# A change to a kernel

A Trainium2 kernel in raw Bass. Each change is traced through the code before it is run; then its result is given, and at the end why.

## The inputs

The reference program's inputs, by name, type and shape:

~~~text
L0_attn_a_hidden_states: float32 [2, 1024, 128]
L0_attn_a_Wq: float32 [128, 256]
L0_attn_a_Wk: float32 [128, 256]
L0_attn_a_Wv: float32 [128, 1024]
L0_attn_a_Wo: float32 [1024, 128]
L0_attn_b_rkv_w: float32 [768, 128]
L0_attn_b_out_w: float32 [128, 256]
L0_attn_b_time_decay: float32 [128]
L0_attn_b_time_first: float32 [128]
L0_attn_b_time_decay_rev: float32 [128]
L0_attn_b_time_first_rev: float32 [128]
L0_ffn_wqkv: float32 [2, 128, 1536]
L0_ffn_q_scale: float32 [2, 64]
L0_ffn_k_scale: float32 [2, 64]
L0_ffn_wo: float32 [2, 512, 128]
L0_ffn_ln_g: float32 [2, 128]
L0_ffn_ln_b: float32 [2, 128]
L0_ffn_w1: float32 [2, 128, 682]
L0_ffn_b1: float32 [2, 682]
L0_ffn_w2: float32 [2, 341, 128]
L0_ffn_b2: float32 [2, 128]
~~~

## The kernel

This version passes the check below. Parts that the changes do not touch are left out, as marked.

~~~python
import math
from contextlib import ExitStack
import numpy as np
import concourse.bass as bass
from concourse import mybir
B, N, D = 2, 1024, 128
P = 128
NT = N // P
TOK = B * N
CH = 512
NCH = TOK // CH
LN_EPS = 1e-5
AH, AF, AV = 16, 16, 64
HG = 4
# ... lines 15 to 22 stand in the diff
HC = [(c * P, min(P, HID - c * P)) for c in range(-(-HID // P))]
NG = DEPTH * NT
# ... lines 25 to 35 left out
GELU_SET = "gelu_and_others"
EXP_SET = "natural_log_exp_and_others"
# ... lines 38 to 47 stand in the diff
    none = np.full((WIN, WIN), NEG)
    mask = np.zeros((P, NT, P), np.float32)
    for t in range(NT):
        mask[:WIN, t] = np.concatenate([own, prev if t else none], axis=1)
        mask[WIN:, t] = np.concatenate([prev, own], axis=1)
    half = np.arange(0, DH, 2, dtype=np.float32)
# ... lines 54 to 59 left out
    scale = base[None, :].astype(np.float64) ** power[:, None].astype(np.float64)
    scale = np.concatenate([scale, scale], axis=-1)
# ... lines 62 to 67 left out
def build(nc, t_in, out):
    nc.disable_value_cache = True
    ctx = ExitStack()
    with ctx:
        def sem(name):
            return ctx.enter_context(nc.semaphore(name))
        def at_least(eng, s, value):
# ... lines 75 to 88 stand in the diff
        ln_inv = sb("ln_inv", [P, 2, CH])
        wqkv = sb("wqkv", [P, DEPTH, 3 * INNER])
        mask = sb("mask", [P, NT, P], BF16)
        rot = sb("rot", [P, DEPTH, 4, NT, DH])
        gains = sb("gains", [P, 2, DEPTH, DH])
        dram = nc.dram_tensor("parts_dram", [2, 3, AH * AF, TOK], BF16, kind="Internal").ap()
        ld_x, ld_const = sem("ld_x"), sem("ld_const")
        ld_tab, ld_qkv, tab_done = sem("ld_tab"), sem("ld_qkv"), sem("tab_done")
        set_up, x_turned, x_in = sem("set_up"), sem("x_turned"), sem("x_in")
# ... lines 98 to 100 left out
        st = sem("stored")
        def y0_chunk(c):
            b, h = divmod(c * CH, N)
            return y0[:, b, 1 + h:1 + h + CH]
# ... lines 105 to 138 left out
        def ln_vector(dve, n):
# ... lines 140 to 145 left out
            dve.wait_ge(ln_done, NCH * (n + 1))
        def normalise(n, eng):
            {nc.tensor: ln_tensor, nc.scalar: ln_scalar, nc.vector: ln_vector}[eng](eng, n)
        def add_stream(dve):
            for c in range(NCH):
                dve.tensor_tensor(x_chunk(c), x_chunk(c), y0_chunk(c), ALU.add).then_inc(ln_added, 1)
        y_done = sem("y_done")
# ... lines 153 to 159 stand in the diff
            for c in range(NCH):
                sp.dma_start(x_tok[:, 4 * c:4 * c + 4, :],
                             t_in["x"].rearrange("b (t p) d -> p (b t) d", p=P)[:, 4 * c:4 * c + 4, :])\
                    .then_inc(ld_x, 16)
                if c == 0:
                    sp.dma_start(square[:, :, :], t_in["square"]).then_inc(ld_const, 16)
                    sp.dma_start(identB[:, :], t_in["identB"]).then_inc(ld_const, 16)
                    sp.dma_start(cols[:, :], t_in["cols"]).then_inc(ld_const, 16)
# ... lines 168 to 181 left out
        def scale_tables(pool):
            pool.wait_ge(ld_tab, 16 * (3 + 2 * DEPTH))
            HF = DH // 2
# ... lines 185 to 190 left out
        def turn_input(pe):
            pe.wait_ge(ld_const, 48)
            pe.wait_ge(ld_x, 16 * NCH)
            for c in range(NCH):
                for k in range(4):
                    last = pe.transpose(ps[c][:, k * P:(k + 1) * P], x_tok[:, 4 * c + k, :], ident)
                last.then_inc(x_turned, 1)
        def copy_input(act):
            act.wait_ge(set_up, 4)
            for c in range(NCH):
                act.wait_ge(x_turned, c + 1)
                act.copy(x_chunk(c), ps[c][:, :]).then_inc(x_in, 1)
        with ExitStack() as s0:
# ... lines 204 to 210 stand in the diff
            ffn(nc, t_in, sb, ps, F, call, y0, y_done, ident, centre, mean, identB, eps_col, cols, at_least,
                wqkv, mask, rot, ld_tab, ld_qkv, tab_done,
                lambda eng: normalise(n, eng))
        run_ffn(0, 1)
        rwkv(nc, t_in, sb, sem, ps, xT, y0, cols, r_x,
             lambda eng: normalise(2, eng), lambda eng, c: eng.wait_ge(ln_done, 2 * NCH + c + 1))
        run_ffn(1, 3)
        store_out(nc, sb, sem, ps, out, xT, ident, st, add_stream,
                  lambda e, c: e.wait_ge(ln_added, NCH + c + 1))
def store_out(nc, sb, sem, ps, out, xT, ident, st, add_stream, x_ready):
    turned, copied = sem("out_turned"), sem("out_copied")
    with ExitStack() as stack:
        o_tok = sb("o_tok", [P, TOK // P, D], stack=stack)
        with nc.Block() as block:
            @block.tensor
            def _(pe):
                for c in range(NCH):
                    x_ready(pe, c)
                    for k in range(4):
                        b, t = divmod(4 * c + k, NT)
                        last = pe.transpose(ps[c][:, k * P:(k + 1) * P], xT[:, b, t * P:(t + 1) * P], ident)
# ... lines 232 to 245 left out
            def _(sp):
                for c in range(NCH):
                    sp.wait_ge((copied, copied2)[c % 2], c // 2 + 1)
# ... lines 249 to 311 stand in the diff
                    def put_out(c):
                        sp.wait_ge(p3_done, 4 * (c + 1))
                        for g in range(4):
                            sp.dma_start(parts[g // 2, :, (g % 2) * P:(g % 2 + 1) * P, c * CH:(c + 1) * CH]
# ... lines 316 to 318 left out
                    sp.dma_start(wqk[:, 0, :], t_in["a_wq"]).then_inc(ld_w, 16)
# ... lines 320 to 328 left out
                    sp.wait_ge(parts_out[0], 128)
                    sp.wait_ge(parts_out[1], 128)
# ... lines 331 to 358 stand in the diff
                        act.wait_ge(r1_done, u + 1)
                        act.copy(part[:, u % 4, 1, (u // 4) % 2, :], rest[:, u % 2, :]).then_inc(p2_done, 1)
                    start["copy_input"](act)
                    normalise(act)
                    for u in range(NQK):
# ... lines 364 to 377 stand in the diff
                        dve.wait_ge(p2_done, u + 1)
                        dve.tensor_tensor(part[:, u % 4, 2, (u // 4) % 2, :], rest[:, u % 2, :],
                                          part[:, u % 4, 1, (u // 4) % 2, :], ALU.subtract).then_inc(p3_done, 1)
                    normalise(dve)
# ... lines 382 to 589 stand in the diff
        p_turned p_out_lo p_out_hi pv_done o_out_0 o_out_1 wo_done mid_done h2_in centred squared var_done
        var_log var_inv normed affine hid_mm gelu_done hid_done w2_done""".split()
    return {n: sem("f_" + n) for n in names}
def ffn(nc, t_in, sb, ps, S, call, y0, y_done, ident, centre, mean, identB, eps_col, cols, at_least,
        wqkv, mask, rot, ld_tab, ld_qkv, tab_done, normalise):
    G0 = call * NG
    with ExitStack() as stack:
        def s(name, shape, dt=F32):
            return sb(f"{name}_{call}", shape, dt, stack)
        y1 = s("y1", [P, B, 1 + N])
        wo = s("wo", [P, INNER // P, D])
# ... lines 601 to 626 left out
        BP = B * P
# ... lines 628 to 632 left out
        turn_bank = ps[5:7]
# ... lines 634 to 651 left out
        def known(eng, value):
            return value if isinstance(value, int) else eng.snap(value)
# ... lines 654 to 667 left out
        with nc.Block() as block:
            @block.sync
            def _(sp):
                def load_wo(l):
                    sp.dma_start(wo[:, :, :], t_in["wo"][l].rearrange("(c p) n -> p c n", p=P))\
                        .then_inc(S["ld_wo"], 16)
                def load_w1(l):
                    sp.dma_start(w1[:, :], t_in["w1"][l]).then_inc(S["ld_w1"], 16)
                def load_w2(l):
                    full = HID // P
# ... lines 678 to 688 left out
                last = NT + 2
# ... lines 690 to 707 left out
            def _(pe):
                def stage(g, par, on1, on2, on3, on4):
# ... lines 710 to 717 left out
                    def project(b, parts=(0, 1, 2)):
# ... lines 719 to 722 left out
                        for k in parts:
                            bank = (*qk_bank, v_bank)[k]
# ... lines 725 to 730 left out
                            last = pe.matmul(bank[:, :], h[:, par, b, :],
# ... lines 732 to 735 left out
                    def similar(b):
# ... lines 737 to 746 left out
                        for hh in range(4):
                            o = hh * P
                            q, k_, kp = qT[:, par2, b, hh], kT[:, par2, b, hh], kT[:, 1 - par2, b, hh]
                            for half in range(2):
                                rows, bank = slice(half * DH, half * DH + DH), sim_bank[half]
# ... lines 752 to 780 left out
                    def attend(b, m, slot):
                        w(pe, "p_out_lo", 2 * m + b + 1)
                        mixed(pe, m, slot)
                        if b == 0:
                            w(pe, "mid_done", m)
                        else:
                            w(pe, "o_out_0", m + 1)
                            if on4:
                                at_least(pe, y_done, G0 + g4 + 1)
                        for pr in range(HEADS // 2):
                            if pr == HEADS // 4:
                                w(pe, "p_out_hi", 2 * m + b + 1)
                            for half, vals in enumerate((v_mix, v_nat)):
                                for sub in range(2):
                                    hd = 2 * pr + sub
                                    last = pe.matmul(
                                        m_bank[sub * DH:(sub + 1) * DH, pr * P + half * WIN:pr * P + (half + 1) * WIN],
                                        vals[:, slot, b, hd * DH:(hd + 1) * DH],
                                        probT[:, b, hd, half * WIN:(half + 1) * WIN],
                                        start=True, stop=True, skip_group_check=True)
                        last.then_inc(S["pv_done"], 1)
# ... lines 802 to 955 left out
            def _(dve):
# ... lines 957 to 959 left out
                def stage(g, par, on1, on2, on3, on4):
# ... lines 961 to 984 left out
                    def rotate(b, k):
# ... lines 986 to 991 left out
                        HF = DH // 2
# ... lines 993 to 1128 left out
    S = {n: sem("r_" + n) for n in names}
    with ExitStack() as stack:
        def s(name, shape, dt=F32):
            return sb("r_" + name, shape, dt, stack)
# ... lines 1133 to 1332 left out
    for at, name in ((COL_LN_G, "L0_ffn_ln_g"), (COL_LN_B, "L0_ffn_ln_b"), (COL_B2, "L0_ffn_b2")):
# ... lines 1334 to 1351 left out
    t_in = {k: nc.dram_tensor(f"in_{k}", a.shape, mybir.dt.from_np(a.dtype), kind="ExternalInput").ap()
            for k, a in arrays.items()}
# ... lines 1354 to 1357 left out
~~~

## The check

Each version is built for the chip and then run in the instruction-level simulator with its race detector on. The run must end, and the outputs must be finite and agree with the reference within bounds. A version can fail by a data race, a semaphore race, a deadlock, NaN or inf, wrong values, a read of memory that it has not written, or a refusal by the build. The simulator fills memory that was never written with NaN and refuses most reads of bytes that still belong to an earlier tile.

## Change 1, to the kernel above

~~~diff
--- before.py
+++ after.py
@@ -15,8 +15,6 @@
 NHG = AH // HG
 PAIRS = [(0, 0), (0, 1), (0, 2), (1, 0), (1, 1), (2, 0)]
 KROWS = AF * len(PAIRS)
-UNITS = [(j, i) for j in range(NT) for i in range(j + 1)]
-NU = len(UNITS)
 DEPTH, HEADS, DH, WIN = 2, 8, 64, 64
 INNER = HEADS * DH
 HID = int(D * 4 * 2 / 3)
@@ -38,10 +36,13 @@
 def shape_constants():
     ident = np.eye(P, dtype=np.float32)
     mean = np.full((P, P), 1.0 / D, np.float32)
-    ones = np.ones((P, P), np.float32)
     m, n = np.arange(P)[:, None], np.arange(P)[None, :]
     causal = (m <= n).astype(np.float32)
-    square = np.stack([ident, ident - mean, mean, ones, causal], axis=1)
+    weight = np.full((P, P), 2.0, np.float32)
+    weight[9::9, 0] = 1.0
+    for h in range(HG):
+        weight[32 * h:32 * h + 27:9, 1] = 1.0
+    square = np.stack([ident, ident - mean, mean, weight, causal], axis=1)
     q, k = np.arange(WIN)[:, None], np.arange(WIN)[None, :]
     own = np.where(k <= q, 0.0, NEG)
     prev = np.where(k >= q, 0.0, NEG)
@@ -75,14 +76,15 @@
             if isinstance(value, int) and value <= 0:
                 return
             eng.wait_ge(s, value)
-        ps = [ctx.enter_context(nc.psum_tensor(f"bank{i}", [P, CH], F32)) for i in range(8)]
+        bank = ctx.enter_context(nc.psum_tensor("bank", [P, 8, CH], F32))
+        ps = [bank[:, i, :] for i in range(8)]
         def sb(name, shape, dt=F32, stack=None):
             return (stack or ctx).enter_context(nc.sbuf_tensor(name, shape, dt))
         xT = sb("xT", [P, B, N])
         y0 = sb("y0", [P, B, 1 + N])
         square = sb("square", [P, 5, P])
         identB = sb("identB", [P, P], BF16)
-        ident, centre, mean, ones, causal = (square[:, k, :] for k in range(5))
+        ident, centre, mean, weight, causal = (square[:, k, :] for k in range(5))
         cols = sb("cols", [P, COLS])
         eps_col = sb("eps_col", [P, 3])
         ln_sqr = sb("ln_sqr", [P, 2, CH])
@@ -153,7 +155,7 @@
         a_x = sem("a_x")
         r_x = sem("r_x")
         x_ready = [lambda e, c: e.wait_ge(x_in, c + 1),
-                   lambda e, c: e.wait_ge(a_x, 2 * B * NHG + 2),
+                   lambda e, c: e.wait_ge(a_x, 2 * B * NHG),
                    lambda e, c: e.wait_ge(ln_added, c + 1),
                    lambda e, c: e.wait_ge(r_x, c + 1)]
         def load_first(sp):
@@ -204,7 +206,7 @@
             x_tok = sb("x_tok", [P, TOK // P, D], stack=s0)
         start = dict(load_first=load_first, load_tables=load_tables, set_constants=set_constants,
                      scale_tables=scale_tables, turn_input=turn_input, copy_input=copy_input)
-        linear_attention(nc, t_in, sb, sem, ps, dram, xT, y0, ident, ones, causal, eps_col,
+        linear_attention(nc, t_in, sb, sem, bank, ps, dram, xT, y0, ident, causal, weight, eps_col,
                          a_x, at_least, y0_chunk, ln_done, lambda eng: normalise(0, eng), start)
         F = ffn_sems(sem)
         def run_ffn(call, n):
@@ -249,63 +251,93 @@
                     sp.dma_start(out.rearrange("b (t p) d -> p (b t) d", p=P)[:, 4 * c:4 * c + 4, :],
                                  o_tok[:, 4 * c:4 * c + 4, :]).then_inc(st, 16)
                 sp.wait_ge(st, 16 * NCH)
-def linear_attention(nc, t_in, sb, sem, ps, parts, xT, y0, ident, ones, causal, eps_col,
+def linear_attention(nc, t_in, sb, sem, bank, ps, parts, xT, y0, ident, causal, weight, eps_col,
                      a_x, at_least, y0_chunk, ln_done, normalise, start):
     NV = AV + 1
-    NS, NA = 3, 4
+    XF, XE, REACH = 1 + AF, 1 + AF + (1 + AF) // 2, 1 + (1 + AF) // 2
+    XM, REST = P // REACH, 32
+    PARTS_OF = ((0, XM), (XM, XF))
+    PAIR, HALF = 2, P // 2
+    NIT = B * NHG
+    ALL = NIT * NT
     ld_w, ld_wo = sem("a_ld_w"), sem("a_ld_wo")
     proj, p1_done, r1_done, p2_done, p3_done = (sem("a_proj"), sem("a_p1_done"), sem("a_r1_done"),
                                                 sem("a_p2_done"), sem("a_p3_done"))
     parts_out = [sem("a_parts_out_0"), sem("a_parts_out_1")]
-    stacked, v_copied = sem("a_stacked"), sem("a_v_copied")
-    v_proj, v_by_act, v_by_dve, v_ones = sem("a_v_proj"), sem("a_v_by_act"), sem("a_v_by_dve"), sem("a_v_ones")
-    scored, squared, weighed, diagonal = sem("a_scored"), sem("a_squared"), sem("a_weighed"), sem("a_diagonal")
-    prefixed, prefix_used = sem("a_prefixed"), sem("a_prefix_used")
-    z_in, z_inv, y_out = sem("a_z_in"), sem("a_z_inv"), sem("a_y_out")
+    stacked, ones_in, pads_in, state_clear = sem("a_stacked"), sem("a_ones_in"), sem("a_pads_in"), sem("a_state_clear")
+    tok_proj, tok_by_act, tok_by_dve, x_wrapped = (sem("a_tok_proj"), sem("a_tok_by_act"), sem("a_tok_by_dve"),
+                                                   sem("a_x_wrapped"))
+    scored, squared, masked = sem("a_scored"), sem("a_squared"), sem("a_masked")
+    fq_in, fk_in, f_turned, f_main_out, f_rest_turned, f_rest_out = (
+        sem("a_fq_in"), sem("a_fk_in"), sem("a_f_turned"), sem("a_f_main_out"), sem("a_f_rest_turned"),
+        sem("a_f_rest_out"))
+    updated, state_out = sem("a_updated"), sem("a_state_out")
+    y_summed, z_in, z_inv, y_out = sem("a_y_summed"), sem("a_z_in"), sem("a_z_inv"), sem("a_y_out")
     y_turned, y_copied, heads_out = sem("a_y_turned"), sem("a_y_copied"), sem("a_heads_out")
-    NIT = B * NHG
+    def place(n):
+        s, j = divmod(n, NT)
+        return s, j, s % NHG
+    def queries_with(n):
+        s, j = divmod(n, NT)
+        return s * (NT - 1) + j
+    def keys_with(n):
+        s, j = divmod(n, NT)
+        return s * (NT - 1) + min(j + 1, NT - 1)
     with ExitStack() as stack:
         def s(name, shape, dt=F32):
             return sb(name, shape, dt, stack)
-        v_now = s("v_now", [P, 2, NT, HG, NV])
-        values = s("values", [P, B * NT, AH, NV])
+        y_feat = s("y_feat", [P, 2, N])
+        values = s("values", [P, NT, AH, NV])
+        x_ext = s("x_ext", [P, NT, 2, AH, XE])
         q_stack = s("q_stack", [P, 2, HG, N], BF16)
         k_stack = s("k_stack", [P, 2, HG, N], BF16)
+        wv = s("wv", [P, AH * AV])
+        wqk = s("wqk", [P, 2, AH * AF])
         def gather(sp, it):
-            b, hg, side = it // NHG, it % NHG, it % 2
-            if not isinstance(it, int):
-                b, hg, side = sp.snap(b), sp.snap(hg), sp.snap(side)
+            b, hg = divmod(it, NHG)
             for qk, st_ in enumerate((q_stack, k_stack)):
                 for r, pair in enumerate(PAIRS):
-                    src = parts[qk, pair[qk], bass.ds(hg * (HG * AF), HG * AF), bass.ds(b * N, N)]
-                    sp.dma_start(st_[r * AF:(r + 1) * AF, bass.ds(side, 1), :, :],
-                                 src.rearrange("(h f) n -> f h n", h=HG)).then_inc(stacked, 16)
-        def copy_values_of(pool, step, side):
-            b, hg = step // NHG, step % NHG
-            pool.tensor_copy(v_now[:, side], values[:, bass.ds(b * NT, NT), bass.ds(hg * HG, HG), :])\
-                .then_inc(v_copied, 1)
-        wv = s("wv", [P, AH * AV])
-        late_by = ["act", "dve", "act", "dve"]
-        LATE = len(late_by)
-        v_late = {eng: sem("a_v_late_" + eng) for eng in sorted(set(late_by))}
-        def take_late(eng, name):
-            for n, by in enumerate(late_by):
-                if by == name:
-                    take_values(eng, 2 * B * NT - LATE + n, ps[3 + n][:, :], v_late[name])
-        def project_values(pe, v, bank):
-            b, j = divmod(v // 2, NT)
-            pe.matmul(bank, y0[:, b, 1 + j * P:1 + (j + 1) * P], wv[:, (v % 2) * CH:(v % 2 + 1) * CH],
-                      start=True, stop=True).then_inc(v_proj, 1)
-        def take_values(eng, v, bank, done):
-            eng.wait_ge(v_proj, v + 1)
-            copy = eng.copy if eng is nc.scalar else eng.tensor_copy
-            copy(values[:, v // 2, 8 * (v % 2):8 * (v % 2) + 8, 0:AV],
-                 bank.rearrange("p (h e) -> p h e", h=8)).then_inc(done, 1)
+                    sp.dma_start(st_[r * AF:(r + 1) * AF, it % 2, :, :],
+                                 parts[qk, pair[qk], hg * (HG * AF):(hg + 1) * (HG * AF), b * N:(b + 1) * N]
+                                 .rearrange("(h f) n -> f h n", h=HG)).then_inc(stacked, 16)
+        UNITS_B = 3 * NT
+        def project_tokens(pe, b, v, at):
+            t, r = divmod(v, 3)
+            moving = wqk[:, :, :].rearrange("p a n -> p (a n)") if r == 0 else wv[:, (r - 1) * CH:r * CH]
+            pe.matmul(at, y0[:, b, 1 + t * P:1 + (t + 1) * P], moving, start=True, stop=True).then_inc(tok_proj, 1)
+        def take_tokens(eng, b, v, at):
+            t, r = divmod(v, 3)
+            eng.wait_ge(tok_proj, UNITS_B * b + v + 1)
+            done = tok_by_act if eng is nc.scalar else tok_by_dve
+            if r == 0:
+                dst = x_ext[:, t].rearrange("p a h f -> p (a h) f")[:, :, 1:XF]
+                src = at.rearrange("p (h f) -> p h f", f=AF)
+                if eng is nc.scalar:
+                    eng.activation(dst, src, ACT.Copy, scale=0.5).then_inc(done, 1)
+                else:
+                    eng.tensor_scalar(dst, src, 0.5, None, ALU.mult).then_inc(done, 1)
+            else:
+                copy = eng.copy if eng is nc.scalar else eng.tensor_copy
+                copy(values[:, t, 8 * (r - 1):8 * r, 0:AV], at.rearrange("p (h e) -> p h e", h=8)).then_inc(done, 1)
+        def tokens_taken(eng, b, v):
+            n = b * UNITS_B + v
+            eng.wait_ge((tok_by_act, tok_by_dve)[n % 2], n // 2 + 1)
+        def wrap(pool, b, t):
+            tokens_taken(pool, b, 3 * t)
+            x = x_ext[:, t].rearrange("p a h f -> p (a h) f")
+            pool.tensor_copy(x[:, :, XF + 1:XE], x[:, :, 1:XE - XF]).then_inc(x_wrapped, 1)
+        def features(eng, main, rest_, x, done):
+            lead = [list(d) for d in x.ap][:-1]
+            for out, (lo, hi) in zip((main, rest_), PARTS_OF):
+                own = x[:, :, lo:hi].unsqueeze(3).to_broadcast([P, HG, hi - lo, REACH])
+                reach = bass.AP(tensor=x.tensor, offset=x.offset + lo, ap=[*lead, [1, hi - lo], [1, REACH]])
+                out = out[:, :, 0:(hi - lo) * REACH].rearrange("p h (i d) -> p h i d", d=REACH)
+                last = eng.tensor_tensor(out, own, reach, ALU.mult)
+            last.then_inc(done, 1)
         with ExitStack() as early:
-            wqk = sb("wqk", [P, 2, AH * AF], F32, early)
             part = sb("part", [P, 4, 3, 2, CH], BF16, early)
             rest = sb("rest", [P, 2, CH], F32, early)
-            NQK, NVU = 4 * NCH, 2 * B * NT - LATE
+            NQK = 4 * NCH
             with nc.Block() as block:
                 @block.sync
                 def _(sp):
@@ -331,28 +363,29 @@
                 @block.gpsimd
                 def _(pool):
                     start["set_constants"](pool)
-                    pool.memset(values[:, :, :, AV:NV], 1.0).then_inc(v_ones, 1)
-                    pool.wait_ge(v_ones, 1)
-                    pool.wait_ge(v_by_act, NT)
-                    pool.wait_ge(v_by_dve, NT)
-                    copy_values_of(pool, 0, 0)
+                    pool.memset(values[:, :, :, AV:NV], 1.0).then_inc(ones_in, 1)
+                    for at in (0, XF):
+                        pool.memset(x_ext[:, :, :, :, at:at + 1], 1.0).then_inc(ones_in, 1)
+                    for t in range(NT):
+                        wrap(pool, 0, t)
                 @block.tensor
                 def _(pe):
                     start["turn_input"](pe)
                     normalise(pe)
                     pe.wait_ge(ld_w, 48)
                     pe.wait_ge(ln_done, NCH)
-                    def values_of(v):
-                        at_least(pe, (v_by_act, v_by_dve)[v % 2], v // 2 - 1)
-                        project_values(pe, v, ps[4 + v % 4][:, :])
+                    def tokens(v):
+                        if v >= 4:
+                            tokens_taken(pe, 0, v - 4)
+                        project_tokens(pe, 0, v, ps[4 + v % 4])
                     for u in range(NQK):
                         c, g = divmod(u, 4)
                         at_least(pe, r1_done, u - 3)
-                        pe.matmul(ps[u % 4][:, :], wqk[:, g // 2, (g % 2) * P:(g % 2 + 1) * P], y0_chunk(c),
+                        pe.matmul(ps[u % 4], wqk[:, g // 2, (g % 2) * P:(g % 2 + 1) * P], y0_chunk(c),
                                   start=True, stop=True).then_inc(proj, 1)
-                        values_of(u)
-                    for v in range(NQK, NVU):
-                        values_of(v)
+                        tokens(u)
+                    for v in range(NQK, UNITS_B):
+                        tokens(v)
                 @block.scalar
                 def _(act):
                     def second(u):
@@ -364,14 +397,14 @@
                         act.wait_ge(proj, u + 1)
                         if u // 4 >= 2:
                             act.wait_ge(parts_out[(u // 4) % 2], 64)
-                        act.copy(part[:, u % 4, 0, (u // 4) % 2, :], ps[u % 4][:, :]).then_inc(p1_done, 1)
+                        act.copy(part[:, u % 4, 0, (u // 4) % 2, :], ps[u % 4]).then_inc(p1_done, 1)
                         if u >= 1:
                             second(u - 1)
                         if u % 2 == 0:
-                            take_values(act, u, ps[4 + u % 4][:, :], v_by_act)
+                            take_tokens(act, 0, u, ps[4 + u % 4])
                     second(NQK - 1)
-                    for v in range(NQK, NVU, 2):
-                        take_values(act, v, ps[4 + v % 4][:, :], v_by_act)
+                    for v in range(NQK, UNITS_B, 2):
+                        take_tokens(act, 0, v, ps[4 + v % 4])
                 @block.vector
                 def _(dve):
                     def third(u):
@@ -382,208 +415,297 @@
                     for u in range(NQK):
                         dve.wait_ge(p1_done, u + 1)
                         at_least(dve, p3_done, u - 1)
-                        dve.tensor_tensor(rest[:, u % 2, :], ps[u % 4][:, :], part[:, u % 4, 0, (u // 4) % 2, :],
+                        dve.tensor_tensor(rest[:, u % 2, :], ps[u % 4], part[:, u % 4, 0, (u // 4) % 2, :],
                                           ALU.subtract).then_inc(r1_done, 1)
                         if u >= 1:
                             third(u - 1)
                         if u % 2:
-                            take_values(dve, u, ps[4 + u % 4][:, :], v_by_dve)
+                            take_tokens(dve, 0, u, ps[4 + u % 4])
                     third(NQK - 1)
-                    for v in range(NQK + 1, NVU, 2):
-                        take_values(dve, v, ps[4 + v % 4][:, :], v_by_dve)
-        v_prefix = s("v_prefix", [P, 2, HG, NV])
-        wo_slot = s("wo_slot", [P, 2, D])
-        sq = s("sq", [P, NA, HG, P])
+                    for v in range(NQK + 1, UNITS_B, 2):
+                        take_tokens(dve, 0, v, ps[4 + v % 4])
+        wo = s("a_wo", [P, AH * AV // P, D])
+        feat_q = s("feat_q", [P, 2, HG, P])
+        feat_k = s("feat_k", [P, 2, HG, P])
+        rest_q = s("rest_q", [P, 2, HG, REST])
+        rest_k = s("rest_k", [P, 2, HG, REST])
+        f_main = s("f_main", [P, 2, HG, P])
+        f_rest = s("f_rest", [P, 2, P])
+        state = s("state", [P, 2, HG + PAIR, NV])
+        sq = s("sq", [P, 2, HG, P])
         sq_diag = s("sq_diag", [P, 2, HG, P])
         z_sum = s("z_sum", [P, 2, HG])
         z_rec = s("z_rec", [P, 2, HG])
         y_tok = s("y_tok", [P, 2, HG * AV])
-        y_feat = s("y_feat", [P, 2, N])
-        score_bank = ps[0:NS]
-        y_bank = ps[3:5]
-        turn_bank = ps[5]
-        out_bank = ps[6:8]
+        score_bank = ps[0:2]
+        y_pair = bank[:, 2:4, 0:PAIR * NV]
+        main_bank, mixed_bank, state_bank, out_bank = ps[4:8]
+        rest_at, turn_at = mixed_bank[:, 0:P], mixed_bank[:, P:P + HG * AV]
+        token_bank = [ps[4], ps[7], ps[2], ps[3]]
+        def y_of(h):
+            return bank[:, 2 + h // PAIR, (h % PAIR) * NV:(h % PAIR + 1) * NV]
         with nc.Block() as block:
             @block.sync
             def _(sp):
-                def load_wo(it):
-                    sp.wait_ge(stacked, (it + 1) * (16 * 2 * len(PAIRS)))
-                    sp.wait_ge(heads_out, it * 2 + 4)
-                    hg = it % NHG if isinstance(it, int) else sp.snap(it % NHG)
-                    sp.dma_start(wo_slot[:, :, :], t_in["a_wo"][bass.ds(hg * (2 * P), 2 * P), :]
-                                 .rearrange("(c p) n -> p c n", p=P)).then_inc(ld_wo, 16)
-                load_wo(0)
+                sp.dma_start(wo[:, :, :], t_in["a_wo"].rearrange("(c p) n -> p c n", p=P)).then_inc(ld_wo, 16)
+                gather(sp, 1)
                 start["load_tables"](sp)
-                with sp.Fori(1, NIT) as it:
-                    sp.wait_ge(heads_out, it * 2 + 2)
+                for it in range(2, NIT):
+                    sp.wait_ge(scored, (it - 1) * NT)
                     gather(sp, it)
-                    load_wo(it)
             @block.gpsimd
             def _(pool):
-                def prefix_sums(step, side):
-                    uses = step * (NT - 2)
-                    if not isinstance(step, int):
-                        uses = pool.snap(uses)
-                    pool.wait_ge(v_copied, step + 1)
-                    for j in range(1, NT - 1):
-                        pool.wait_ge(prefix_used, uses + j)
-                        before = v_now[:, side, 0]
-                        if j > 1:
-                            before = v_prefix[:, (j - 1) % 2]
-                            pool.wait_ge(prefixed, uses + j - 1)
-                        pool.tensor_tensor(v_prefix[:, j % 2], before, v_now[:, side, j], ALU.add)\
-                            .then_inc(prefixed, 1)
-                def next_values(step, side):
-                    pool.wait_ge(heads_out, step * 2 + 2)
-                    copy_values_of(pool, step, side)
-                prefix_sums(0, 0)
-                next_values(1, 1)
-                prefix_sums(1, 1)
-                with pool.Fori(1, NIT // 2) as pair:
-                    for side in range(2):
-                        step = pair * 2 + side
-                        next_values(step, side)
-                        prefix_sums(step, side)
+                def key_features(n):
+                    s_, j, hg = place(n)
+                    if j == NT - 1:
+                        return
+                    b = s_ // NHG
+                    pool.wait_ge(x_wrapped, b * NT + j + 1)
+                    made = keys_with(n) - 1
+                    at_least(pool, updated, made - 1)
+                    x = x_ext[:, j, 1, hg * HG:(hg + 1) * HG, :]
+                    features(pool, feat_k[:, made % 2], rest_k[:, made % 2], x, fk_in)
+                for feat in (feat_q, feat_k):
+                    pool.memset(feat[:, :, :, XM * REACH:P], 0.0).then_inc(pads_in, 1)
+                for feat in (rest_q, rest_k):
+                    pool.memset(feat[:, :, :, (XF - XM) * REACH:REST], 0.0).then_inc(pads_in, 1)
+                for n in range(ALL):
+                    if n == ALL // B:
+                        for t in range(NT):
+                            wrap(pool, 1, t)
+                    key_features(n)
                 start["scale_tables"](pool)
             @block.tensor
             def _(pe):
-                pe.sem_inc(heads_out, 4)
-                pe.sem_inc(weighed, NA)
-                pe.sem_inc(prefix_used, 2)
-                pe.sem_inc(y_turned, 2)
-                def known(value):
-                    return value if isinstance(value, int) else pe.snap(value)
-                def scores(step, units, side, k):
-                    j, i = UNITS[k]
-                    if k == 0:
-                        pe.wait_ge(stacked, (step + 1) * (16 * 2 * len(PAIRS)))
-                    pe.wait_ge(squared, units + k + 1)
+                def scores(n):
+                    s_, j, hg = place(n)
+                    if j == 0:
+                        pe.wait_ge(stacked, (s_ + 1) * (16 * 2 * len(PAIRS)))
+                    at_least(pe, squared, n - 1)
                     for h in range(HG):
-                        last = pe.matmul(score_bank[k % NS][:, h * P:(h + 1) * P],
-                                         k_stack[0:KROWS, side, h, i * P:(i + 1) * P],
-                                         q_stack[0:KROWS, side, h, j * P:(j + 1) * P],
+                        last = pe.matmul(score_bank[n % 2][:, h * P:(h + 1) * P],
+                                         k_stack[0:KROWS, s_ % 2, h, j * P:(j + 1) * P],
+                                         q_stack[0:KROWS, s_ % 2, h, j * P:(j + 1) * P],
                                          start=True, stop=True, skip_group_check=True)
                     last.then_inc(scored, 1)
-                def attend(step, side, last_step):
-                    units, tiles, uses = (known(step * c) for c in (NU, NT, NT - 2))
-                    def turn(j):
-                        pe.wait_ge(y_out, tiles + j + 1 + 2)
-                        pe.wait_ge(y_copied, tiles + j + 1)
-                        for c in range(2):
-                            last = pe.transpose(turn_bank[:, (j % 2) * 256 + c * P:(j % 2) * 256 + (c + 1) * P],
-                                                y_tok[:, j % 2, c * P:(c + 1) * P], ident)
-                        last.then_inc(y_turned, 1)
-                    def output(half, c):
-                        pe.wait_ge(y_copied, tiles + (half + 1) * (NT // 2) + 2)
-                        pe.wait_ge(a_x, step * 2 + half + 1)
-                        last = pe.matmul(out_bank[half][:, :], wo_slot[:, c, :],
-                                         y_feat[:, c, half * CH:(half + 1) * CH], start=(c == 0), stop=(c == 1))
-                        if c == 1:
-                            last.then_inc(heads_out, 1)
-                    pe.wait_ge(v_copied, step + 1)
-                    for k, (j, i) in enumerate(UNITS):
-                        if i == 0:
-                            pe.wait_ge(y_out, tiles + j + 1)
-                            if j == 1:
-                                pe.matmul(y_bank[1][:, 0:HG * NV], ones, v_now[:, side, 0],
-                                          start=True, stop=False, skip_group_check=True)
-                            elif j:
-                                pe.wait_ge(prefixed, uses + j - 1)
-                                pe.matmul(y_bank[j % 2][:, 0:HG * NV], ones, v_prefix[:, (j - 1) % 2],
-                                          start=True, stop=False, skip_group_check=True).then_inc(prefix_used, 1)
-                        if k + NS < NU:
-                            scores(step, units, side, k + NS)
-                        elif not last_step:
-                            scores(step + 1, units + NU, 1 - side, k + NS - NU)
-                        if i == j:
-                            pe.wait_ge(diagonal, tiles + j + 1)
-                        else:
-                            pe.wait_ge(squared, units + k + 1 + NS)
-                        a = sq_diag[:, j % 2] if i == j else sq[:, k % NA]
-                        for h in range(HG):
-                            last = pe.matmul(y_bank[j % 2][:, h * NV:(h + 1) * NV], a[:, h, :],
-                                             v_now[:, side, i, h, :],
-                                             start=(j == 0 and h == 0), stop=(i == j), skip_group_check=True)
-                        last.then_inc(weighed, 1)
-                        if j >= 1 and i == 1:
-                            turn(j - 1)
-                    pe.wait_ge(ld_wo, (step + 1) * 16)
-                    output(0, 0)
-                    turn(NT - 1)
-                    output(0, 1)
-                    output(1, 0)
-                    output(1, 1)
-                for n in range(LATE):
-                    if n == 3:
-                        for k in range(NS):
-                            scores(0, 0, 0, k)
-                    project_values(pe, 2 * B * NT - LATE + n, ps[3 + n][:, :])
-                for name in sorted(v_late):
-                    pe.wait_ge(v_late[name], late_by.count(name))
-                with pe.Fori(0, NIT // 2 - 1) as pair:
-                    for side in range(2):
-                        attend(pe.snap(pair * 2 + side), side, False)
-                attend(NIT - 2, 0, False)
-                attend(NIT - 1, 1, True)
+                def own_tile(n):
+                    s_, j, hg = place(n)
+                    pe.wait_ge(masked, n + 1)
+                    at_least(pe, y_out, n)
+                    for h in range(HG):
+                        for r in range(0, P, HALF):
+                            last = pe.matmul(y_of(h)[r:r + HALF], sq_diag[:, n % 2, h, r:r + HALF],
+                                             values[:, j, hg * HG + h, :],
+                                             start=(h % PAIR == 0), stop=(j == 0), skip_group_check=True)
+                    if j == 0:
+                        last.then_inc(y_summed, 1)
+                def earlier_tiles(n):
+                    s_, j, hg = place(n)
+                    if j == 0:
+                        return
+                    i = queries_with(n)
+                    pe.wait_ge(f_main_out, i)
+                    pe.wait_ge(state_out, keys_with(n - 1))
+                    side = i % 2
+                    st = state[:, (keys_with(n - 1) - 1) % 2]
+                    for h in range(HG):
+                        for r in range(0, P, HALF):
+                            pe.matmul(y_of(h)[r:r + HALF], f_main[:, side, h, r:r + HALF], st[:, h, :],
+                                      start=False, stop=False, skip_group_check=True)
+                    pe.wait_ge(f_rest_out, i)
+                    for r in range(0, P, HALF):
+                        for p in range(PAIR):
+                            rows = slice(p * HALF, (p + 1) * HALF)
+                            last = pe.matmul(bank[r:r + HALF, 2 + p, 0:PAIR * NV], f_rest[rows, side, r:r + HALF],
+                                             st[rows, HG:HG + PAIR, :].rearrange("p h e -> p (h e)"),
+                                             start=False, stop=True, skip_group_check=True)
+                    last.then_inc(y_summed, 1)
+                def update(n):
+                    s_, j, hg = place(n)
+                    if j == NT - 1:
+                        return
+                    made = keys_with(n) - 1
+                    pe.wait_ge(fk_in, made + 1)
+                    at_least(pe, state_out, made)
+                    for h in range(HG):
+                        for r in range(0, P, HALF):
+                            pe.matmul(state_bank[r:r + HALF, h * NV:(h + 1) * NV],
+                                      feat_k[:, made % 2, h, r:r + HALF], values[:, j, hg * HG + h, :],
+                                      start=(j == 0 and h == 0), stop=(j == NT - 2), skip_group_check=True)
+                    for h in range(HG):
+                        at = (HG + h % PAIR) * NV
+                        last = pe.matmul(state_bank[REST * h:REST * (h + 1), at:at + NV],
+                                         rest_k[:, made % 2, h, :], values[:, j, hg * HG + h, :],
+                                         start=False, stop=(j == NT - 2), skip_group_check=True)
+                    last.then_inc(updated, 1)
+                def turn_features(n):
+                    if n >= ALL or n % NT == 0:
+                        return
+                    i = queries_with(n)
+                    pe.wait_ge(fq_in, i)
+                    at_least(pe, f_main_out, i - 1)
+                    for h in range(HG):
+                        last = pe.transpose(main_bank[:, h * P:(h + 1) * P], feat_q[:, i % 2, h, :], ident)
+                    last.then_inc(f_turned, 1)
+                    at_least(pe, f_rest_out, i - 1)
+                    at_least(pe, y_copied, n - 2)
+                    pe.transpose(rest_at, rest_q[:, i % 2].rearrange("p h f -> p (h f)"), ident).then_inc(f_rest_turned, 1)
+                def turn_y(n):
+                    if n < 0:
+                        return
+                    pe.wait_ge(y_out, n + 1)
+                    at_least(pe, y_copied, n)
+                    at_least(pe, f_rest_out, queries_with(n + 1))
+                    for c in range(2):
+                        last = pe.transpose(turn_at[:, c * P:(c + 1) * P], y_tok[:, n % 2, c * P:(c + 1) * P], ident)
+                    last.then_inc(y_turned, 1)
+                def output(g, c):
+                    if g < 0:
+                        return
+                    s_, half = divmod(g, 2)
+                    if c == 0:
+                        pe.wait_ge(ld_wo, 16)
+                        pe.wait_ge(y_copied, s_ * NT + (half + 1) * (NT // 2))
+                        at_least(pe, a_x, g)
+                    last = pe.matmul(out_bank, wo[:, 2 * (s_ % NHG) + c, :],
+                                     y_feat[:, c, half * CH:(half + 1) * CH], start=(c == 0), stop=(c == 1))
+                    if c == 1:
+                        last.then_inc(heads_out, 1)
+                pe.wait_ge(pads_in, 4)
+                pe.wait_ge(state_clear, 1)
+                scores(0)
+                scores(1)
+                for n in range(ALL):
+                    s_, j, hg = place(n)
+                    own_tile(n)
+                    earlier_tiles(n)
+                    update(n)
+                    turn_features(n + 1)
+                    if n + 2 < ALL:
+                        scores(n + 2)
+                    turn_y(n - 1)
+                    if j in (5, 6):
+                        output(2 * s_, j - 5)
+                    if j in (1, 2):
+                        output(2 * s_ - 1, j - 1)
+                    if n == ALL // B - 1:
+                        pe.wait_ge(y_out, n + 1)
+                        pe.wait_ge(f_main_out, queries_with(n))
+                        pe.wait_ge(a_x, 2 * s_ + 1)
+                        for v in range(UNITS_B):
+                            if v >= 4:
+                                tokens_taken(pe, 1, v - 4)
+                            project_tokens(pe, 1, v, token_bank[v % 4])
+                        for v in range(UNITS_B - 4, UNITS_B):
+                            tokens_taken(pe, 1, v)
+                turn_y(ALL - 1)
+                output(2 * NIT - 1, 0)
+                output(2 * NIT - 1, 1)
             @block.scalar
             def _(act):
-                act.sem_inc(squared, NS)
-                act.sem_inc(y_copied, 2)
-                take_late(act, "act")
-                with act.Fori(0, NIT) as it:
-                    units, tiles, outs = act.snap(it * NU), act.snap(it * NT), act.snap(it * 2)
-                    def copy_turned(j):
-                        act.wait_ge(y_turned, tiles + j + 1 + 2)
-                        act.wait_ge(heads_out, outs + 4)
-                        act.copy(y_feat[:, :, j * P:(j + 1) * P],
-                                 turn_bank[:, (j % 2) * 256:(j % 2) * 256 + 256]
-                                 .rearrange("p (c n) -> p c n", c=2)).then_inc(y_copied, 1)
-                    for k, (j, i) in enumerate(UNITS):
-                        act.wait_ge(scored, units + k + 1)
-                        act.wait_ge(weighed, units + k + 1)
-                        act.activation(sq[:, k % NA], score_bank[k % NS][:, :].rearrange("p (h n) -> p h n", h=HG),
-                                       ACT.Square, bias=eps_col[:, 2:3], scale=0.25).then_inc(squared, 1)
-                        if j >= 1 and i == min(2, j) and not (j == 1):
-                            copy_turned(j - 1)
-                        if j == 2 and i == 0:
-                            copy_turned(0)
-                    copy_turned(NT - 1)
+                def take_state(n):
+                    s_, j, hg = place(n)
+                    if j == NT - 1:
+                        return
+                    made = keys_with(n) - 1
+                    act.wait_ge(updated, made + 1)
+                    act.copy(state[:, made % 2].rearrange("p h e -> p (h e)"), state_bank[:, 0:(HG + PAIR) * NV])\
+                        .then_inc(state_out, 1)
+                def take_main(n):
+                    if n >= ALL or n % NT == 0:
+                        return
+                    i = queries_with(n)
+                    act.wait_ge(f_turned, i)
+                    act.activation(f_main[:, i % 2], main_bank.rearrange("p (h n) -> p h n", h=HG), ACT.Copy,
+                                   scale=weight[:, 0:1]).then_inc(f_main_out, 1)
+                def take_rest(n):
+                    if n >= ALL or n % NT == 0:
+                        return
+                    i = queries_with(n)
+                    act.wait_ge(f_rest_turned, i)
+                    act.activation(f_rest[:, i % 2], rest_at, ACT.Copy, scale=weight[:, 1:2]).then_inc(f_rest_out, 1)
+                def square(n):
+                    if n >= ALL:
+                        return
+                    act.wait_ge(scored, n + 1)
+                    at_least(act, masked, n - 1)
+                    act.activation(sq[:, n % 2], score_bank[n % 2].rearrange("p (h n) -> p h n", h=HG),
+                                   ACT.Square, bias=eps_col[:, 2:3], scale=0.25).then_inc(squared, 1)
+                def copy_y(n):
+                    if n < 0:
+                        return
+                    s_, j, hg = place(n)
+                    act.wait_ge(y_turned, n + 1)
+                    at_least(act, heads_out, 2 * (s_ - 1) + j // (NT // 2) + 1)
+                    act.copy(y_feat[:, :, j * P:(j + 1) * P], turn_at.rearrange("p (c n) -> p c n", c=2))\
+                        .then_inc(y_copied, 1)
+                square(0)
+                square(1)
+                for n in range(ALL):
+                    take_state(n)
+                    take_main(n + 1)
+                    take_rest(n + 1)
+                    square(n + 2)
+                    copy_y(n - 1)
+                    if n == ALL // B - 1:
+                        for v in range(0, UNITS_B, 2):
+                            take_tokens(act, 1, v, token_bank[v % 4])
+                copy_y(ALL - 1)
             @block.vector
             def _(dve):
-                dve.sem_inc(y_out, 2)
-                dve.sem_inc(a_x, 2)
-                def known(value):
-                    return value if isinstance(value, int) else dve.snap(value)
-                def add_heads(it, half):
-                    dve.wait_ge(heads_out, it * 2 + half + 1 + 4)
-                    dst = xT[:, bass.ds(known(it // NHG), 1), half * CH:(half + 1) * CH]
-                    dve.tensor_tensor(dst, dst, out_bank[half][:, :], ALU.add).then_inc(a_x, 1)
-                def normalise_step(it, first):
-                    units, tiles = known(it * NU), known(it * NT)
-                    for j in range(NT):
-                        k = UNITS.index((j, j))
-                        dve.wait_ge(squared, units + k + 1 + NS)
-                        dve.scalar_tensor_tensor(sq_diag[:, j % 2], sq[:, k % NA], 1.0,
-                                                 causal.unsqueeze(1).to_broadcast([P, HG, P]),
-                                                 ALU.add, ALU.mult).then_inc(diagonal, 1)
-                        dve.wait_ge(weighed, units + k + 1 + NA)
-                        yb = y_bank[j % 2][:, 0:HG * NV].rearrange("p (h e) -> p h e", h=HG)
-                        dve.tensor_scalar(z_sum[:, j % 2], yb[:, :, AV], 2e-12, None, ALU.add).then_inc(z_in, 1)
-                        dve.wait_ge(z_in, tiles + j + 1)
-                        dve.reciprocal(z_rec[:, j % 2], z_sum[:, j % 2]).then_inc(z_inv, 1)
-                        dve.wait_ge(z_inv, tiles + j + 1)
-                        dve.wait_ge(y_turned, tiles + j + 1)
-                        dve.tensor_tensor(y_tok[:, j % 2].rearrange("p (h e) -> p h e", h=HG), yb[:, :, 0:AV],
-                                          z_rec[:, j % 2].unsqueeze(2).to_broadcast([P, HG, AV]), ALU.mult)\
-                            .then_inc(y_out, 1)
-                        if j == 1 and not first:
-                            add_heads(known(it - 1), 1)
-                    add_heads(it, 0)
-                take_late(dve, "dve")
-                normalise_step(0, True)
-                with dve.Fori(1, NIT) as it:
-                    normalise_step(it, False)
-                add_heads(NIT - 1, 1)
+                def mask_own(n):
+                    if n >= ALL:
+                        return
+                    dve.wait_ge(squared, n + 1)
+                    at_least(dve, y_summed, n - 1)
+                    dve.scalar_tensor_tensor(sq_diag[:, n % 2], sq[:, n % 2], 1.0,
+                                             causal.unsqueeze(1).to_broadcast([P, HG, P]),
+                                             ALU.add, ALU.mult).then_inc(masked, 1)
+                def query_features(n):
+                    if n >= ALL or n % NT == 0:
+                        return
+                    s_, j, hg = place(n)
+                    i = queries_with(n)
+                    dve.wait_ge(x_wrapped, s_ // NHG * NT + j + 1)
+                    at_least(dve, f_rest_turned, i - 2)
+                    x = x_ext[:, j, 0, hg * HG:(hg + 1) * HG, :]
+                    features(dve, feat_q[:, i % 2], rest_q[:, i % 2], x, fq_in)
+                def normalise_tile(n):
+                    yb = y_pair.rearrange("p a (h e) -> p a h e", e=NV)
+                    zs, zr = (z[:, n % 2].rearrange("p (a h) -> p a h", a=2) for z in (z_sum, z_rec))
+                    dve.wait_ge(y_summed, n + 1)
+                    dve.tensor_scalar(zs, yb[:, :, :, AV], 2e-12, None, ALU.add).then_inc(z_in, 1)
+                    dve.wait_ge(z_in, n + 1)
+                    dve.reciprocal(z_rec[:, n % 2], z_sum[:, n % 2]).then_inc(z_inv, 1)
+                    dve.wait_ge(z_inv, n + 1)
+                    at_least(dve, y_turned, n - 1)
+                    dve.tensor_tensor(y_tok[:, n % 2].rearrange("p (a h e) -> p a h e", a=2, h=PAIR),
+                                      yb[:, :, :, 0:AV], zr.unsqueeze(3).to_broadcast([P, 2, PAIR, AV]), ALU.mult)\
+                        .then_inc(y_out, 1)
+                def add_heads(g):
+                    s_, half = divmod(g, 2)
+                    dve.wait_ge(heads_out, g + 1)
+                    dst = xT[:, s_ // NHG, half * CH:(half + 1) * CH]
+                    dve.tensor_tensor(dst, dst, out_bank, ALU.add).then_inc(a_x, 1)
+                dve.memset(state_bank, 0.0).then_inc(state_clear, 1)
+                mask_own(0)
+                query_features(1)
+                for n in range(ALL):
+                    s_, j, hg = place(n)
+                    mask_own(n + 1)
+                    last = n == ALL // B - 1
+                    if not last:
+                        query_features(n + 2)
+                    if j == 7:
+                        add_heads(2 * s_)
+                    if j == 3 and s_:
+                        add_heads(2 * s_ - 1)
+                    normalise_tile(n)
+                    if last:
+                        for v in range(1, UNITS_B, 2):
+                            take_tokens(dve, 1, v, token_bank[v % 4])
+                        query_features(n + 2)
+                add_heads(2 * NIT - 1)
 def ffn_sems(sem):
     names = """ld_wo ld_w1 ld_w2 set_up h_in qkv_done qk_squared v_out v_mixed_0 v_mixed_1 ss_in ss_clipped ss_log
         qk_inv qk_rotated qk_summed qk_normed qk_turned q_out k_out sim_done max_done exp_done sum_inv p_normed
~~~

### Trace

1. The hunks, in order.
 - Constants: `UNITS` and `NU` go. `square` slot 3 becomes `weight`.
 - PSUM: one `bank` [P, 8, CH] with `ps[i]` as views. `x_ready[1]` waits `a_x` at 2*B*NHG.
 - `linear_attention` head: `x_ext`, a one-batch `values`, `y_feat` and `wqk` kept, new semaphores. `gather` uses static indices and adds to `stacked`.
 - Block 1: token projection through banks 4 to 7, with `tok_proj`, `tok_by_act`, `tok_by_dve`, `wrap`.
 - Block 2 buffers: `feat_*`, `rest_*`, `f_main`, `f_rest`, `state`, `sq`. Banks 0-1 hold scores, 2-3 y, 4 main, 5 rest and turned y, 6 state, 7 out.
 - Block 2 SP: one `wo` load, `gather(sp, 1)`, then gathers 2 to 7 behind `scored`. The old `load_wo` waits are gone.
 - Block 2 pool, tensor, scalar and vector: an unrolled loop over ALL = 64 tiles.

2. Algebra. XF = 17, REACH = 9, XE = 25, XM = 14. The main part holds 14*9 = 126 features and the rest 3*9 = 27. Cyclic distances 0 to 8 among 17 entries give 153 pairs, each unordered pair once. Squares need weight 1 and cross terms 2; `weight[9::9, 0] = 1.0` leaves row 0 at 2, which makes the constant 2 of (1+x)^2 + 1. For the rest, rows 32h, 32h+9 and 32h+18 get 1. This matches `ALU.add` of 1.0 on the diagonal tile. The values close.

3. `x_ext` bytes. Columns 0 and 17 come from the memsets, 1..16 from `take_tokens`, 18..24 from `wrap` (7 elements out of 1:8). The farthest read is lo = 14, index 14+2+8 = 24, inside 25. The pads 126:128 and 27:32 are cleared under `pads_in`, and PE waits for 4. All bytes are written.

4. Does the state bank hold stale bits? `dve.memset(state_bank, 0.0)` precedes PE through `state_clear`. At j = 0, h = 0, both halves use start=True, clearing the bits of all four quadrants. Rest outputs go to quadrant h, column (4 + h%2)*65, without start; their bits are clear, so the first write overwrites. The cross blocks stay at the memset's zero. `earlier_tiles` therefore adds zero for the wrong head. Closed.

5. y banks. `start=(h % PAIR == 0)` is issued for r = 0 and 64, clearing banks 2 and 3 once each; h = 1 and 3 use disjoint columns. The two row tiles of the rest matmuls write bank 2+p, hence different banks, as the Trainium skill's PSUM page asks for row tiles. `own_tile(n)` waits `y_out` n. Closed.

6. Batch switch, n = 31. PE waits `y_out` 32, `f_main_out` 28 and `a_x` 7 before banks 4, 7, 2, 3 are reused. The last readers of the old `x_ext` are `key_features(30)` (through `fk_in`, 28) and `query_features(31)` (through `fq_in`, 28); PE has waited for both before `tok_proj` passes 24. Pool wraps behind `tokens_taken(pool, 1, 3*t)`. DVE postpones `query_features(33)`, which needs `x_wrapped` 10. There is no cycle.

7. First trips for deadlock. ACT squares 0 and 1; DVE masks 0; PE needs `masked` 1, `fk_in` 1, `fq_in` 1; `scores(2)` needs `squared` 1. ACT `square(2)` needs `masked` 1. At n = 1, `mask_own(2)` needs `squared` 3 and `y_summed` 1, both available. Middle, n = 11 (s=1, j=3): DVE `add_heads(1)` needs `heads_out` 2, issued by PE at n = 10. It moves on.

8. The `stacked` counter. Each gather issues 2*6 = 12 DMAs of +16, or 192. PE waits `(s_ + 1) * 192`. Previously `load_wo(0)` held SP at `stacked` 192 before any second gather, and `load_wo(it)` held it at (it+1)*192 before the next one. Now SP runs `sp.dma_start(wo...)` and `gather(sp, 1)` with no wait on `stacked`. Can gather 1 supply part of the 192 that `scores(0)` waits for? Where gather 0 is issued is left out, but no printed SP line waits on `stacked`; the printed waits before block 2 are on `p3_done` and `parts_out`.

9. That question does not depend on the hidden lines alone, so gather 2 is tested. SP waits `scored` (2-1)*8 = 8. `scores(0)` to `scores(7)` prove only `stacked` >= 192, gather 0's share. Gather 1's 12 DMAs may still be in flight when gather 2's 12 start on the same semaphore. PE's `scores(8)` waits for 384. If one DMA of gather 1 is late and one of gather 2 early, 192 + 11*16 + 16 = 384 is met while side 1 is incomplete. Nothing else on SP or PE waits for gather 1. The DMA page of the Trainium skill says completion is not FIFO per issuing engine and that two DMAs in flight on one semaphore can pass a wait early. The same holds for gathers 3 to 7: each is released by `scored` of the step before the preceding gather's use. This is a wait that different increments can meet.

10. The side reuse itself is sound: gather 2 overwrites side 0 only after `scored` 8, when all reads of that side are finished.

11. Bank 5. At trip n PE runs `turn_features(n+1)`, writing `rest_at`, then `turn_y(n-1)`, writing `turn_at` in the same bank. ACT's `take_rest(n+1)` reads `rest_at`. `turn_y(n-1)` waits `f_rest_out` at `queries_with(n)`, one short of the read just enabled. With n = 1: the wait is for 1, and the read is the second. `scores(3)` needs `squared` 2, which ACT gave before its loop. `y_copied` does not cover it either. So an ACT read and a PE write of one bank and the same quadrants are unordered, at disjoint columns; `scores` in between makes real overlap a matter of timing.

12. Weighing. The `stacked` mixing has no ordering line at any step and is first met at `scores(0)`, or at latest `scores(8)`. The bank 5 overlap is second, depends on timing and is met from n = 1. Arithmetic, bits and buffers otherwise close. The forecast is a semaphore race on `stacked`, with the bank conflict as the next likeliest failure.

Verdict before the run: it fails with a semaphore race (chance of passing: 24 in 100).

### Result

The version failed with a data race.

~~~text
PsumBankConflict: PSUM bank conflict (core 0): Activation READ(bank) and the earlier PE WRITE(bank) both use PSUM bank 5, partitions 0-31, and nothing orders them: the earlier instruction is PE instruction #144 and engine Activation is only synchronized with PE instructions through #138.
Prior Instruction I-958 :  PE Matmult out=[dt.float32@bank_set+2816:[[4096, 128], [1, 128]]] in=[dt.float32@square_set:[[640, 128], [1, 128]], dt.float32@y_tok_set+128:[[512, 128], [1, 128]]] start_tensor_calc=True stop_tensor_calc=True is_transpose=True tile_size=(128, 128) tile_position=(0, 0)  update:S[a_y_turned]++1
Current Instruction I-4418 : ACT Activation wait:S[a_f_rest_turned]>=2 out=[dt.float32@f_rest_set:[[256, 128], [1, 128]]] in=[dt.float32@bank_set+2560:[[4096, 128], [1, 128]], 0, dt.float32@square_set+385:[[640, 128], [1, 1]], 0] func=ActivationFunctionType.Copy  update:S[a_f_rest_out]++1
~~~

## Trying a fix

Step 11 found it: I-958 is `turn_y(0)`, and I-4418, waiting `a_f_rest_turned` 2, is `take_rest(2)`, in bank 5. The wait must also cover trip n's rest transpose, capped at `ALL` for the tail. Step 9's `stacked` mixing is mended in `gather` too.

~~~diff
--- before.py
+++ after.py
@@ -295,4 +295,5 @@
         wqk = s("wqk", [P, 2, AH * AF])
         def gather(sp, it):
+            at_least(sp, stacked, it * (16 * 2 * len(PAIRS)))
             b, hg = divmod(it, NHG)
             for qk, st_ in enumerate((q_stack, k_stack)):
@@ -556,5 +557,5 @@
                     pe.wait_ge(y_out, n + 1)
                     at_least(pe, y_copied, n)
-                    at_least(pe, f_rest_out, queries_with(n + 1))
+                    at_least(pe, f_rest_out, queries_with(min(n + 2, ALL)))
                     for c in range(2):
                         last = pe.transpose(turn_at[:, c * P:(c + 1) * P], y_tok[:, n % 2, c * P:(c + 1) * P], ident)
~~~

`turn_y(n - 1)` now follows `take_rest(n + 1)`, which ACT reaches without needing that `turn_y`; the cap gives 56, the total, for the last call. Each `gather` starts only after the preceding one has landed, so its increments follow those counted by `scores`. The new SP wait for 192 assumes that gather 0 is issued in the left-out lines, which is likely. A further hidden fault in the large rewrite is the main risk. Chance of passing: 80 in 100.

The patched version passed the check.

The run confirms that no bank conflict remains in the check; it was not run on a chip. The patch cures the reported fault and gives up PE starting `turn_y` while ACT still reads `rest_at`; making `take_rest` wait on `y_turned` would also order the pair. The `gather` wait keeps two gathers from being in flight together. It guessed that gather 0 stands in left-out lines, and no run tested that hunk alone.

## Why change 1 failed

The deciding rule is in the PSUM page of the Trainium skill: two engines must be ordered per bank and 32-partition quadrant, even at disjoint columns. If the two accesses overlap on a chip, it raises `PSUM_COLLISION` and the read mostly returns wrong data.

Before the change bank 5 held only turned y during the attention loop, with ACT as its one reader. ACT copied each tile ahead of a later `squared` for which PE waited before the next `turn`.

The trace in hindsight. Step 11 found the reported pair with the right counts. Step 12 went wrong: it ranked this conflict second because it "depends on timing". The check asks for an order, and Step 11 had shown that neither `f_rest_out`, `squared` nor `y_copied` gives one, so it is present on every schedule from n = 1.

Step 12 also let the `stacked` fault be "first met at `scores(0)`", although Step 8 had left gather 0 open. The place that printed lines alone establish is `scores(8)`. That is trip n = 6, since `scores(n + 2)` issues it, well after n = 1. Putting those two trips side by side would have ranked the bank conflict first.

The `stacked` fault is sound reasoning by the DMA page, but no run shows it. In the patched version each gather first waits for the full count of all earlier ones, so its increments are ordered after those that `scores` counts.

To carry over. When two regions share a PSUM bank, check every access by one engine against every access by another in the same quadrants of that bank, reads against reads included, count the wait against the newest access already enabled, and rank the unordered pairs by the loop trip in which each is first reached.
